# A change to a kernel

A Trainium2 kernel in raw Bass. Each change is traced through the code before it is run; then its result is given, and at the end why.

## The inputs

From the reference program:

~~~python
kernel_name = 'mk_flamingo_gated_d2_seqx_r4_4bfe82'
~~~

The reference program's inputs, by name, type and shape:

~~~text
x: float32 [4, 1024, 256]
ctx_1024: float32 [4, 77, 256]
mask_BxS2_bf0: bool [4, 77]
g_xattn: float32 [2]
g_ffn: float32 [2]
L0_xattn_Wq_c: float32 [256, 256]
L0_xattn_bq_c: float32 [256]
L0_xattn_Wk_s: float32 [256, 256]
L0_xattn_bk_s: float32 [256]
L0_xattn_Wv_s: float32 [256, 256]
L0_xattn_bv_s: float32 [256]
L0_xattn_Wq_s: float32 [256, 256]
L0_xattn_bq_s: float32 [256]
L0_xattn_Wk_c: float32 [256, 256]
L0_xattn_bk_c: float32 [256]
L0_xattn_Wv_c: float32 [256, 256]
L0_xattn_bv_c: float32 [256]
L0_xattn_Wg: float32 [256, 512]
L0_xattn_bg: float32 [256]
L0_ffn_Wr: float32 [256, 8]
L0_ffn_Wi: float32 [8, 256, 256]
L0_ffn_Wo: float32 [8, 256, 256]
L1_xattn_W: float32 [256, 256]
L1_xattn_b: float32 [256]
L1_ffn_w1_w: float32 [1024, 256]
L1_ffn_w1_s: float32 [1024]
L1_ffn_w2_w: float32 [1024, 256]
L1_ffn_w2_s: float32 [1024]
L1_ffn_h1_w: float32 [1024, 1024]
L1_ffn_h1_s: float32 [1024]
L1_ffn_h2_w: float32 [1024, 1024]
L1_ffn_h2_s: float32 [1024]
L1_ffn_w3_w: float32 [256, 1024]
L1_ffn_w3_s: float32 [256]
~~~

## The kernel

This version passes the check below. Parts that the changes do not touch are left out, as marked.

~~~python
from contextlib import ExitStack
import numpy as np
import concourse.bass as bass
from concourse import mybir
F32 = mybir.dt.float32
F32R = mybir.dt.float32r
BF16 = mybir.dt.bfloat16
I32 = mybir.dt.int32
U8 = mybir.dt.uint8
U16 = mybir.dt.uint16
ALU = mybir.AluOpType
ACT = mybir.ActivationFunctionType
X = mybir.AxisListType.X
P = 128
B, S, D, L = 4, 1024, 256, 77
KC = D // P
JT = S // P
NT = B * JT
G = 4
NG = NT // G
GN = G * P
E = 8
HID = 1024
HC = HID // P
BL = B * L
NW = (2 * KC + 2 * HC) * HID + HC * D
SLICE = 2048
REST_SLICES = (NW - HC * HID) // SLICE
NCHECK = NW // SLICE
# ... lines 30 to 33 left out
LP = 96
COLS = ["bk_s", "bq_s", "bv_s", "bv_c", "bq_c", "bk_c", "b1"]
ROWS = ["bv_s", "bg", "bv_c"]
REST = ["w1", "w2", "w3", "h1"]
# ... lines 38 to 40 left out
XUPD_A = NT
STATS_A = 2 * B + B
UP_A = NT
def program(nc, d):
    ctx = ExitStack()
    with ctx:
# ... lines 47 to 51 left out
        def place(region, name, shape, dt=F32, at=None):
            size = int(np.prod(shape[1:])) * bytes_of.get(dt, 4)
            size = -(-size // 32) * 32
            start = cursor[region] if at is None else at
# ... lines 56 to 60 left out
        x = place("x", "x_residual", [P, NT, D])
# ... lines 62 to 64 left out
        mv = place("small", "ln_mean_var", [P, NT, 2])
        veps = place("small", "ln_var_eps", [P, NT])
        rstd = place("small", "ln_rstd", [P, NT])
# ... lines 68 to 77 left out
        lowsum = place("small", "low_half_sums", [P, NCHECK])
        lowcol = place("small", "low_half_sum", [P, 1])
        flag = place("small", "weights_not_short", [1, 1])
        wexp_h = place("weights", "expert_high", [P, KC, E * D], F32R)
        wexp_l = place("weights", "expert_low", [P, KC, E * D], F32R)
        wi_at = cursor["weights"]
        wi = place("weights", "expert_in", [P, KC, E, D])
        wo_at = cursor["weights"]
        wo = place("weights", "expert_out", [P, KC, E, D])
        KT = place("weights", "keys_T", [P, KC, BL])
        QT = place("weights", "queries_T", [P, KC, BL])
        VV = place("weights", "values_and_gate", [LP, B, 2 * D])
        IT = place("weights", "interpolation_T", [LP, S])
# ... lines 91 to 100 left out
        th = place("weights", "gate_tanh", [P, 2, D])
        ssb = place("weights", "sub2char_of_tile", [P, 2, D])
        u1 = place("weights", "update", [P, 2, D])
        P1T = place("weights", "probs_T", [LP, S], at=wo_at)
        SS = place("weights", "sub2char_and_gate", [LP, B, 2 * D])
        h2_at, rest_at = room["weights"][0], wi_at
        n_h2, n_rest = HC * HID, NW - HC * HID
        h2_raw = place("weights", "mlp_h2", [P, n_h2], at=h2_at)
        h2_round = place("weights", "mlp_h2_rounded", [P, n_h2], F32R, at=h2_at)
        rest_raw = place("weights", "mlp_rest", [P, n_rest], at=rest_at)
        rest_round = place("weights", "mlp_rest_rounded", [P, n_rest], F32R, at=rest_at)
        mlp_f, mlp_r, at = {}, {}, 0
# ... lines 113 to 118 left out
        assert n_h2 * 4 <= wi_at - h2_at and n_rest % SLICE == 0 and n_h2 % SLICE == 0
# ... lines 120 to 132 left out
        yk = place("work", "context_kept", [LP, B, D + 1])
# ... lines 134 to 141 left out
        dump = place("work", "examined", [P, SLICE], BF16)
# ... lines 143 to 149 left out
        wr = place("work", "router", [P, KC, E])
        wrh = place("work", "router_high", [P, KC, E], F32R)
        wrl = place("work", "router_low", [P, KC, E], F32R)
        lgT = place("work", "logits_T", [E, GN])
        lg = place("work", "logits", [P, G, 2 * E])
        top = place("work", "top8", [P, G, E])
        want = place("work", "to_mark", [P, G, E])
        marked = place("work", "marked", [P, G, 2 * E])
        lsub = place("work", "logits_less_max", [P, G, E])
        pex = place("work", "expert_exp", [P, G, E])
# ... lines 160 to 162 left out
        pm = place("work", "expert_masked", [P, G, E])
        coef = place("work", "expert_weight", [P, 2, G, E])
# ... lines 165 to 167 left out
        PT = place("work", "probs_c_T", [LP, GN])
# ... lines 169 to 174 left out
        h2_part = place("work", "mlp_h2_slice", [P, SLICE])
# ... lines 176 to 190 left out
        ps = ctx.enter_context(nc.psum_tensor("psum", [P, 8, 512], F32))
# ... lines 192 to 197 left out
        rest_in = sem("mlp_rest_loaded")
# ... lines 199 to 203 left out
        zero_ready = sem("zero_rows_ready")
        dstep = sem("vector_step_done")
        pstep = sem("pool_step_done")
# ... lines 207 to 213 left out
        ex_ps = sem("expert_product_in_psum")
        ex_h = sem("expert_high_saved")
        ex_l = sem("expert_low_saved")
        stats = sem("ln_stats_ready")
        inv = sem("ln_rstd_ready")
# ... lines 219 to 247 left out
        th_r = sem("gate_tanh_ready")
        ss_r = sem("sub2char_of_tile_saved")
        up_r = sem("update_ready")
# ... lines 251 to 296 left out
        def of(t, i, *rest):
            return t[:, bass.ds(i, 1)].rearrange("p o c -> p (o c)")
        class Steps:
# ... lines 300 to 306 left out
            def link(self, ins):
                self.mark(ins)
                self.wait()
            def enter(self, i, per):
                self.first = self.start + self.n
                self.start, self.n, self.per = self.first + i * per, 0, per
            def leave(self, passes):
                assert self.n == self.per, (self.n, self.per)
                self.start, self.n = self.first + passes * self.per, 0
        def weave(c, tile, step):
            k = 0
            for i, f in enumerate(step):
                if i in TILE_BEFORE:
                    tile(c - 1, k)
# ... lines 321 to 326 stand in the diff
        @block.sync
        def _(sp):
            for t, n in ((ctxT, "ctxT"), (cols, "cols"), (ident, "ident"), (rows, "rows"), (ctxr, "ctx"),
                         (maskT, "maskT"), (wr, "Wr"), (sc1, "scales")):
                sp.dma_start(t[:], d[n]).then_inc(small_in, 16)
            sp.dma_start(graw[:], d["gates"].partition_broadcast(P)).then_inc(small_in, 16)
            sp.dma_start(sc3[:], d["w3_s"].partition_broadcast(P)).then_inc(small_in, 16)
            sp.wait_ge(aw1_in, 16)
            for b in range(B):
                if b == 1:
                    sp.dma_start(wi[:], d["Wi"]).then_inc(exp_in, 16)
                    sp.dma_start(wo[:], d["Wo"]).then_inc(exp_in, 16)
                sp.dma_start(x[:, b * JT:(b + 1) * JT, :], d["x"][b].rearrange("(p j) c -> p j c", p=P)
                             ).then_inc(x_in[b], 16)
# ... lines 341 to 347 stand in the diff
                sp.dma_start(h2_part[:].rearrange("p (k c) -> p k c", k=rows_k),
                             d["h2"][:, i * rows_k:(i + 1) * rows_k, :]).then_inc(part_in, 16)
                if i == 0:
                    for n in REST:
                        sp.dma_start(mlp_f[n], d[n]).then_inc(rest_in, 16)
            sp.wait_ge(y_ps, 4 * NT)
            sp.dma_start(mlp_f["h2"], d["h2"]).then_inc(h2_in, 16)
            with sp.Fori(0, NG) as n:
                sp.wait_ge(xupd, XUPD_A + G + n * G)
                src = x[:, bass.ds(n * G, G), :]
                dst = d["out"][bass.ds(n, 1)].rearrange("o p j c -> p (o j) c")
# ... lines 359 to 363 left out
        def _(pe):
            mm = pe.matmul
# ... lines 366 to 371 left out
            for n, w in enumerate(AW[:N_FIRST]):
                for m in range(KC):
                    for k in range(KC):
                        last = mm(ps[:, 2 * n + m, 0:BL], wa(w)[:, k, m * P:(m + 1) * P], ctxT[:, k, :],
# ... lines 376 to 379 left out
            for n, (w, src) in enumerate((("Wq_c", KT), ("Wk_c", QT))):
                for m in range(KC):
                    for k in range(KC):
                        last = mm(ps[:, 2 * n + m, 0:BL], wa(w)[:, k, m * P:(m + 1) * P], src[:, k, :],
# ... lines 384 to 386 left out
            for bank, src, bias in ((4, KT, "bq_c"), (5, QT, "bk_c")):
                for b in range(B):
                    for k in range(KC):
                        last = mm(ps[0:L, bank, b:b + 1], src[:, k, b * L:(b + 1) * L], col(bias, k),
# ... lines 391 to 394 left out
            for b in range(B):
# ... lines 396 to 398 left out
                for half, (src, w, bias) in enumerate(((ctxT, "Wv_sT", "bv_s"), (VT, "WgT0", "bg"))):
                    o = ps[0:L, bank, half * D:(half + 1) * D]
                    for k in range(KC):
                        mm(o, src[:, k, b * L:(b + 1) * L], wa(w)[:, k, :], start=(k == 0), stop=False)
                    last = mm(o, ones[0:1, 0:L], row(bias), start=False, stop=True)
                last.then_inc(val_ps, 1)
            pe.wait_ge(val_v, 2 * B)
            def expert(e):
# ... lines 407 to 411 left out
                for m in range(KC):
                    for k in range(KC):
                        last = mm(ps[:, e % 4, m * D:(m + 1) * D], wi[:, k, e, m * P:(m + 1) * P], wo[:, k, e, :],
                                  start=(k == 0), stop=(k == KC - 1))
                last.then_inc(ex_ps, 1)
# ... lines 417 to 422 left out
            def a_back_scores(c):
                pe.wait_ge(xT_r, (c + 1) * JT)
                pe.wait_ge(map_b, 2 * c + 2)
                for h in range(2):
                    for k in range(KC):
                        last = mm(ps[0:L, 6 + h, :], A2b[:, k, :], xnT[:, k, h * 512:(h + 1) * 512],
                                  start=(k == 0), stop=(k == KC - 1))
                last.then_inc(s2_ps, 1)
            def a_scores_T(c):
                for h in range(2):
                    for k in range(KC):
                        last = mm(ps[0:L, 4 + h, :], A1b[:, k, :], xnT[:, k, h * 512:(h + 1) * 512],
# ... lines 435 to 450 left out
            def a_pool(c):
                pe.wait_ge(p2t_v, 2 * c + 2)
                for j in range(JT):
                    last = mm(ps[0:L, 6, 0:D], P2T[:, j, :], xn[:, j, :], start=(j == 0), stop=(j == JT - 1))
# ... lines 455 to 460 left out
            def a_sub2char(c):
                pe.wait_ge(t2_v, c + 1)
                for m in range(KC):
                    for k in range(KC):
                        last = mm(ps[:, 7, m * L:(m + 1) * L], wa("Wv_cT")[:, k, m * P:(m + 1) * P], t2T[:, k, :],
                                  start=(k == 0), stop=(k == KC - 1))
                last.then_inc(st_ps, 1)
                for k in range(KC):
                    mm(ps[0:L, 6, 0:D], t2T[:, k, :], wa("Wv_cT")[:, k, :], start=(k == 0), stop=False)
                mm(ps[0:L, 6, 0:D], ones[0:1, 0:L], row("bv_c"), start=False, stop=True).then_inc(so_ps, 1)
            def a_probs_T(c):
                for q in range(2):
                    pe.wait_ge(e1n, c * JT + (q + 1) * G)
                    for j in range(G):
                        last = pe.transpose(ps[0:L, 4 + q, j * P:(j + 1) * P], E1[:, q * G + j, :], ident[:])
                    last.then_inc(p1t_ps, 1)
            def a_sub2char_gate(c):
                pe.wait_ge(st_v, 2 * c + 2)
                for m in range(KC):
                    last = mm(ps[0:L, 7, 0:D], sT[:, m, :], wa("WgT1")[:, m, :], start=(m == 0), stop=(m == KC - 1))
                last.then_inc(sg_ps, 1)
            def a_sum(b, j):
                if j == 0:
# ... lines 484 to 497 stand in the diff
            pe.wait_ge(map_v, 6)
            for k, f in enumerate(steps):
                f(0)
                for e in EXPERTS_AFTER.get(k, ()):
                    expert(e)
            pe.wait_ge(ex_l, E)
            pe.wait_ge(it_in, 16)
            pe.wait_ge(zero_ready, 4)
# ... lines 506 to 514 stand in the diff
                for j in tiles:
                    pe.wait_ge(xn_r, NT + 1 + j + G * g)
                    pe.wait_ge(xT_r, NT - 1 + j + G * g)
                    transposes(xn[:, s * G + j, :], j % 2, tp)
            def b_route_T(g, s):
                pe.wait_ge(xT_r, NT + G + G * g)
                n = 0
                for k in range(KC):
                    for a, c in ((xTh, wrh), (xTl, wrh), (xTh, wrl)):
                        last = mm(ps[0:E, 0, :], c[:, k, :], a[:, s, k, :], start=(n == 0), stop=(n == 3 * KC - 1))
                        n += 1
                last.then_inc(rt_ps, 1)
            def b_route(g):
                if not isinstance(g, int):
# ... lines 529 to 531 left out
                for j in range(G):
                    last = pe.transpose(ps[:, 1, j * E:(j + 1) * E], lgT[:, j * P:(j + 1) * P], ident[0:E, 0:E])
                last.then_inc(rb_ps, 1)
            def b_experts(g, s, i):
# ... lines 536 to 538 left out
                for k in range(KC):
                    for a, c in ((xTh, wexp_h), (xTh, wexp_l), (xTl, wexp_h)):
                        last = mm(ps[:, 4 + i % 4, :], a[:, s, k, j * P:(j + 1) * P],
# ... lines 542 to 545 left out
            def c_turn(c, before):
                if before is not None:
# ... lines 548 to 553 left out
            def c_project(c):
                pe.wait_ge(xTc_r, G * c + G)
                for m in range(KC):
                    for k in range(KC):
                        last = mm(ps[:, 2 + m, :], wa("W1T")[:, k, m * P:(m + 1) * P], xcT[:, k, :],
                                  start=(k == 0), stop=(k == KC - 1))
                    last.then_inc(xp_ps, 1)
            def c_scores_T(c, b):
                pe.wait_ge(yb_r, b + 1)
                pe.wait_ge(xp_r, 2 * c + 2)
                for k in range(KC):
                    last = mm(ps[0:L, 2, :], yTb[:, k, :], xpT[:, k, :], start=(k == 0), stop=(k == KC - 1))
# ... lines 566 to 576 left out
            def c_attend(c, b, routed):
                pe.wait_ge(pt_r, c + 1)
                if routed is not None:
                    pe.wait_ge(lg_r, routed + 1)
                for j in range(G):
                    mm(ps[:, j, 0:D + 1], PT[:, j * P:(j + 1) * P], of(yk, b), start=True, stop=True
                       ).then_inc(o_ps, 1)
            def bc_pass(g, s, c, b, before, ahead):
                steps = {}
                if ahead:
                    steps[2] = [lambda: b_turn(g + 1, 1 - s, (0, 1), before)]
                    steps[4] = [lambda: b_turn(g + 1, 1 - s, (2, 3), None)]
                    steps[6] = [lambda: b_route_T(g + 1, 1 - s)]
                    steps[9] = [lambda: b_route(g + 1)]
                if c is not None:
                    steps[5] = [lambda: c_turn(c, None if ahead else before)]
                    steps[7] = [lambda: c_project(c)]
                    steps[8] = [lambda: c_scores_T(c, b)]
                    steps.setdefault(9, []).append(lambda: c_scores(c))
                    steps[11] = [lambda: c_probs_T(c)]
# ... lines 597 to 608 stand in the diff
            bc_pass(NG - 1, 1, NG - 2, B - 1, NG - 2, False)
            c_turn(NG - 1, NG - 1)
            c_project(NG - 1)
            c_scores_T(NG - 1, B - 1)
            c_scores(NG - 1)
            c_probs_T(NG - 1)
            c_attend(NG - 1, B - 1, None)
            pe.wait_ge(xupc, 1 + NT)
            pe.wait_ge(fl_v, 1)
            mm(ps[0:1, 5, 0:1], lowcol[:], onec[:], start=True, stop=True).then_inc(fl_ps, 1)
            def stage_d(short):
                if short:
# ... lines 621 to 625 left out
                def product(o, stationary, moving, last_k, n_k, k):
                    parts = [(a, b) for a in stationary for b in moving]
                    for i, (a, b) in enumerate(parts):
                        last = mm(o, a, b, start=(k == 0 and i == 0), stop=(k == n_k - 1 and i == len(parts) - 1))
                    return last
                def turn(n):
                    for j in range(G):
                        pe.wait_ge(xn_r, 2 * NT + 1 + j + G * n)
                        pe.wait_ge(xT_r, 2 * NT - 1 + j + G * n)
                        transposes(xd[:, j, :], j % 2, tp)
                def hidden_ready(n, layer, k):
                    if short:
                        pe.wait_ge(lo_r, 3 * HC * n + HC * layer + k + 1)
                    elif layer == 0:
# ... lines 640 to 642 left out
                def group(n, ahead):
                    pe.wait_ge(xT_r, 2 * NT + G + G * n)
                    for c in range(HC):
# ... lines 646 to 648 left out
                        else:
                            pe.wait_ge(up_r, UP_A + G * n - 2 + 2 * c)
# ... lines 651 to 655 left out
                    for layer, (name, src) in enumerate((("h1", ha), ("h2", hb))):
                        if short and layer:
                            pe.wait_ge(h2_rd, n_h2 // SLICE)
# ... lines 659 to 685 left out
            with pe.Else():
                pe.wait_ge(again_in, 16 * (len(REST) + 1))
                stage_d(False)
        @block.scalar
        def _(act):
            act.dma_start(aw[:, 0:N_FIRST], d["aw"][:, 0:N_FIRST]).then_inc(aw1_in, 16)
            act.dma_start(aw[:, N_FIRST:], d["aw"][:, N_FIRST:]).then_inc(aw2_in, 16)
            act.dma_start(IT[:], d["interp"]).then_inc(it_in, 16)
            act.wait_ge(small_in, N_SMALL)
            act.activation(gt[:], graw[:], ACT.Tanh).then_inc(gate_ready, 1)
# ... lines 696 to 698 left out
            def expert(e):
                act.wait_ge(ex_ps, e + 1)
                act.activation(wexp_h[:, :, e * D:(e + 1) * D],
                               ps[:, e % 4, :].rearrange("p (m c) -> p m c", m=KC), ACT.Copy).then_inc(ex_h, 1)
            def a_turn(c, q):
                for j in range(q * G, (q + 1) * G):
                    act.wait_ge(tp, c * JT + (j + 1))
                    act.activation(xnT[:, :, j * P:(j + 1) * P],
                                   ps[:, 4 + j % 2, 0:D].rearrange("p (k c) -> p k c", k=KC), ACT.Copy
# ... lines 708 to 713 left out
            def a_exp_back(c):
                act.wait_ge(s2_b, c + 1)
                for h in range(2):
                    act.activation(P2[:, h * 512:(h + 1) * 512], ps[0:L, 6 + h, :], ACT.Exp, bias=mx2[:, 2:3],
                                   scale=1.0, accum_out=rs2[:, h:h + 1]).then_inc(p2_r, 1)
            def a_exp(c):
                for j in range(JT):
                    if j % G == 0:
                        act.wait_ge(nm_r, 2 * c + (j // G + 1))
                    act.activation(E1[:, j, :], ps[:, 4 + j // G, (j % G) * L:(j % G + 1) * L], ACT.Exp,
                                   bias=nm1[:, j:j + 1], scale=1.0, accum_out=rs1[:, j:j + 1]).then_inc(e1_r, 1)
            def a_probs_T(c):
                for q in range(2):
                    act.wait_ge(p1t_ps, 2 * c + (q + 1))
                    act.activation(P1T[0:L, q * GN:(q + 1) * GN], ps[0:L, 4 + q, :], ACT.Copy).then_inc(p1t_v, 1)
            def a_sum(b, j):
                q = j % 2
# ... lines 731 to 738 stand in the diff
                     a_exp, nothing, nothing, nothing, a_probs_T, nothing]
            for k, f in enumerate(steps):
                if k == 9:
                    act.wait_ge(zero_ready, 4)
                f(0)
                for e in EXPERTS_AFTER.get(k, ()):
# ... lines 745 to 752 stand in the diff
                               accum_out=lowsum[:, bass.ds(column, 1)]).then_inc(ck_r, 1)
                act.wait_ge(ck_r, before + 1)
            def rest_slice(i, before):
                part = slice(i * SLICE, (i + 1) * SLICE) if isinstance(i, int) else bass.ds(i * SLICE, SLICE)
                examine(rest_raw[:, part], i, before)
                act.activation(rest_round[:, part], rest_raw[:, part], ACT.Copy).then_inc(rd_r, 1)
            def h2_slice(i, before):
                act.wait_ge(part_in, 16 * i + 16)
                examine(h2_part[:], REST_SLICES + i, before)
            def b_high(g, s, tiles):
                for j in tiles:
                    act.wait_ge(tp, NT + 1 + j + G * g)
                    act.activation(xTh[:, s, :, j * P:(j + 1) * P],
                                   ps[:, j % 2, 0:D].rearrange("p (k c) -> p k c", k=KC), ACT.Copy
                                   ).then_inc(xh_r, 1)
            def b_logits(g):
                act.wait_ge(rt_ps, g + 1)
                act.activation(lgT[:], ps[0:E, 0, :], ACT.Copy).then_inc(rt_s, 1)
            def b_exp(g):
                act.wait_ge(lg_r, g + 1)
                act.activation(pex[:], lsub[:], ACT.Exp).then_inc(ee_r, 1)
            def c_turn(c):
                for j in range(G):
                    act.wait_ge(tpc, 1 + j + G * c)
                    act.activation(xcT[:, :, j * P:(j + 1) * P],
                                   ps[:, 2 + j % 2, 0:D].rearrange("p (k c) -> p k c", k=KC), ACT.Copy).then_inc(xTc_r, 1)
# ... lines 779 to 786 left out
            def c_exp(c):
                act.wait_ge(mc_r, c + 1)
                for j in range(G):
                    act.activation(EC[:, j, :], ps[:, 3, j * L:(j + 1) * L], ACT.Exp, bias=nmc[:, j:j + 1],
                                   scale=1.0).then_inc(ec_r, 1)
            def c_probs_T(c):
                act.wait_ge(pt_ps, c + 1)
                act.activation(PT[0:L, :], ps[0:L, 2, :], ACT.Copy).then_inc(pt_r, 1)
            def bc_pass(g, s, c, b):
                if g is not None:
                    b_high(g, s, range(G))
                if c is not None:
                    c_turn(c)
                if g is not None:
                    b_logits(g)
                if c is not None:
                    c_project(c)
                    c_scores_T(c, b)
                    c_exp(c)
                    c_probs_T(c)
# ... lines 807 to 823 stand in the diff
            act.activation(flag[:], ps[0:1, 5, 0:1], ACT.Copy).then_inc(fl_r, 1)
            def stage_d(short):
                def turn(n):
                    for j in range(G):
                        act.wait_ge(tp, 2 * NT + 1 + j + G * n)
                        dst, done = (xdT_h, xh_r) if short else (xdT_f, xT_r)
                        act.activation(dst[:, :, j * P:(j + 1) * P],
                                       ps[:, j % 2, 0:D].rearrange("p (k c) -> p k c", k=KC), ACT.Copy
                                       ).then_inc(done, 1)
                def high(c, full, part, ready, count):
                    if short:
                        act.wait_ge(ready, count)
                        act.activation(part[:, c, :], full[:, c, :], ACT.Copy).then_inc(hi_r, 1)
                def group(n, ahead):
                    for c in range(HC):
                        act.wait_ge(d1_ps, HC * n + c + 1)
                        act.activation(ha_f[:, c, :], ps[:, 2 + 2 * (c % 2), :], ACT.Silu,
                                       scale=sc1[:, 0, c:c + 1]).then_inc(sil_r, 1)
# ... lines 842 to 844 left out
                    for layer, (full, part) in enumerate(((hb_f, hb_h), (ha_f, ha_h))):
                        for c in range(HC):
                            q = 2 * HC * n + HC * layer + c + 1
                            act.wait_ge(d2_ps, q)
                            act.activation(full[:, c, :], ps[:, 6 + c % 2, :], ACT.Gelu,
                                           scale=sc1[:, 2 + layer, c:c + 1]).then_inc(g_r, 1)
# ... lines 851 to 861 left out
            with act.Else():
                act.wait_ge(rd_r, REST_SLICES)
                act.wait_ge(h2_rd, n_h2 // SLICE)
                for n in REST + ["h2"]:
# ... lines 866 to 868 left out
        def _(dve):
            st = Steps(dve, dstep)
            def wait_alone(s, value):
                if not isinstance(value, int):
# ... lines 873 to 877 left out
            def measure(tile, k):
                st.mark(dve.bn_stats(stat[:, k, :], of(x, tile)))
            def aggregate(t0, n, k, done):
                steps_alone()
                for j in range(n):
                    st.mark(dve.bn_aggr(agg[:, k + j, :], stat[:, k + j, :]))
                steps_alone()
                dve.tensor_copy(mv[:, bass.ds(t0, n), :], agg[:, k:k + n, :]).then_inc(done, 1)
            def normalise(tile, dst, done=xn_r):
                dve.tensor_scalar(dst, of(x, tile), mv[:, bass.ds(tile, 1), 0:1].rearrange("p o c -> p (o c)"),
                                  rstd[:, bass.ds(tile, 1)], ALU.subtract, ALU.mult).then_inc(done, 1)
# ... lines 889 to 893 left out
            dve.memset(VV[64:LP], 0.0).then_inc(zero_ready, 1)
            dve.memset(yk[64:LP], 0.0).then_inc(zero_ready, 1)
            dve.wait_ge(zero_ready, 2)
            dve.wait_ge(small_in, N_SMALL)
            dve.wait_ge(gate_ready, 1)
            st.link(dve.tensor_scalar(gh[:], gt[:, 0:1], 0.5, None, ALU.mult))
            st.link(dve.tensor_scalar(sc3[:], sc3[:], gt[:, 3:4], None, ALU.mult))
            st.link(dve.tensor_scalar(keep[:], maskT[:], -1.0, 1.0, ALU.mult, ALU.add))
# ... lines 902 to 906 left out
            for n, (dst, bias) in enumerate(((KT, "bk_s"), (QT, "bq_s"), (VT, "bv_s"))):
# ... lines 908 to 911 left out
            def batch_stats(b):
                dve.wait_ge(x_in[b], 16)
                for j in range(JT):
                    measure(b * JT + j, j)
                aggregate(b * JT, JT, 0, stats)
            batch_stats(0)
            for n, dst in enumerate((A1, A2)):
# ... lines 919 to 921 left out
            for n, (bank, dst) in enumerate(((4, c1), (5, c2))):
                dve.wait_ge(map_ps, 5 + n)
                dve.tensor_scalar(dst[:], ps[0:L, bank, 0:B], SCALE, None, ALU.mult).then_inc(map_v, 1)
            for b in range(B):
                dve.wait_ge(val_ps, b + 1)
                dve.tensor_scalar(VV[0:L, b, 0:D], ps[0:L, 6 + b % 2, 0:D], gh[0:L, 0:1], None, ALU.mult
                                  ).then_inc(val_v, 1)
                dve.tensor_copy(VV[0:L, b, D:2 * D], ps[0:L, 6 + b % 2, D:2 * D]).then_inc(val_v, 1)
            def expert(e):
                dve.wait_ge(ex_h, e + 1)
                dve.tensor_tensor(wexp_l[:, :, e * D:(e + 1) * D], ps[:, e % 4, :].rearrange("p (m c) -> p m c", m=KC),
                                  wexp_h[:, :, e * D:(e + 1) * D].bitcast(F32), ALU.subtract).then_inc(ex_l, 1)
            dve.wait_ge(map_v, 6)
            def a_start(c):
                st.mark(dve.tensor_copy(c1b[:], c1[:, bass.ds(c, 1)]))
                st.wait()
                dve.tensor_copy(A1b[:], A1[:, :, bass.ds(c * L, L)]).then_inc(map_b, 1)
                dve.tensor_copy(A2b[:], A2[:, :, bass.ds(c * L, L)]).then_inc(map_b, 1)
                for j in range(JT):
                    normalise(c * JT + j, xn[:, j, :])
            def a_max_back(c):
                dve.wait_ge(s2_ps, c + 1)
                st.link(dve.tensor_reduce(mx2[:, 0:1], ps[0:L, 6:8, :], mybir.AxisListType.XY, ALU.max))
                st.link(dve.tensor_scalar(mx2[:, 1:2], mx2[:, 0:1], c2[:, bass.ds(c, 1)], None, ALU.add))
                dve.tensor_tensor(mx2[:, 2:3], c2[:, bass.ds(c, 1)], mx2[:, 1:2], ALU.subtract).then_inc(s2_b, 1)
# ... lines 947 to 952 left out
            def a_probs_back_T(c):
# ... lines 954 to 957 left out
                st.link(dve.tensor_tensor(rs2[:, 2:3], rs2[:, 0:1], rs2[:, 1:2], ALU.add))
                st.link(dve.reciprocal(rs2[:, 3:4], rs2[:, 2:3]))
            def a_pool(c):
                for q in range(2):
                    dve.wait_ge(e1_r, c * JT + (q + 1) * G)
                    st.link(dve.reciprocal(ri1[:, q * G:(q + 1) * G], rs1[:, q * G:(q + 1) * G]))
# ... lines 964 to 970 left out
            def a_sub2char(c):
                dve.wait_ge(st_ps, c + 1)
                for m in range(KC):
                    dve.tensor_scalar(sT[:, m, :], ps[:, 7, m * L:(m + 1) * L], col("bv_c", m), None, ALU.add
                                      ).then_inc(st_v, 1)
                dve.wait_ge(so_ps, c + 1)
                dve.tensor_scalar(SS[0:L, bass.ds(c, 1), 0:D].rearrange("p o c -> p (o c)"), ps[0:L, 6, 0:D],
                                  gh[0:L, 0:1], None, ALU.mult).then_inc(so_v, 1)
            def a_sub2char_gate(c):
                dve.wait_ge(sg_ps, c + 1)
                dve.tensor_copy(SS[0:L, bass.ds(c, 1), D:2 * D].rearrange("p o c -> p (o c)"), ps[0:L, 7, 0:D]
                                ).then_inc(sg_v, 1)
            def a_sum(b, j):
                q = j % 2
# ... lines 985 to 1002 stand in the diff
            steps = [nothing, nothing, a_max_back, nothing, a_max, a_probs_back_T, a_pool, a_pooled_T,
                     a_sub2char, nothing, a_sub2char_gate]
# ... lines 1005 to 1020 stand in the diff
                a_start(c)
                weave(c, a_sum, steps)
                a_sum_end(c - 1)
            st.leave(B - 1)
            st.link(dve.tensor_copy(wrh[:], wr[:]))
            st.link(dve.tensor_tensor(wrl[:], wr[:], wrh[:].bitcast(F32), ALU.subtract))
            dve.memset(lg[:, 0:2, :], FAR).then_inc(y_free, 1)
            dve.memset(lg[:, 2:4, :], FAR).then_inc(y_free, 1)
            dve.memset(want[:, 0:2, :], FAR).then_inc(y_free, 1)
            dve.memset(want[:, 2:4, :], FAR).then_inc(y_free, 1)
            dve.wait_ge(y_free, 4)
            def b_norm(g, s, tiles):
                dve.wait_ge(tp, NT - G + G * g)
# ... lines 1034 to 1042 stand in the diff
                    t = slice(j * P, (j + 1) * P)
                    dve.tensor_tensor(xTl[:, s, :, t], ps[:, j % 2, 0:D].rearrange("p (k c) -> p k c", k=KC),
                                      xTh[:, s, :, t].bitcast(F32), ALU.subtract).then_inc(xT_r, 1)
            def b_route(g, s):
                dve.wait_ge(rb_ps, g + 1)
                st.mark(dve.tensor_copy(lg[:, :, 0:E], ps[:, 1, 0:G * E].rearrange("p (j e) -> p j e", j=G)))
                steps_alone()
                for j in range(G):
                    st.mark(dve.max(top[:, j, :], lg[:, j, 0:E]))
                st.wait()
                dve.tensor_tensor(lsub[:], lg[:, :, 0:E], top[:, :, 0:1].broadcast_to([P, G, E]), ALU.subtract
                                  ).then_inc(lg_r, 1)
# ... lines 1055 to 1059 left out
                st.link(dve.tensor_reduce(sme[:], pex[:], X, ALU.add))
                st.mark(dve.scalar_tensor_tensor(pm[:], marked[:, :, 0:E], TAKEN, pex[:], ALU.is_ge, ALU.mult))
                st.link(dve.reciprocal(rie[:], sme[:]))
                st.link(dve.tensor_scalar(rig[:], rie[:], gt[:, 2:3], None, ALU.mult))
                st.link(dve.tensor_tensor(coef[:, s], pm[:], rig[:].unsqueeze(2).broadcast_to([P, G, E]), ALU.mult))
            def b_add(g, s, m):
                for h in range(2):
                    for i in (2 * m, 2 * m + 1):
# ... lines 1068 to 1074 left out
                        ins = dve.scalar_tensor_tensor(of(x, G * g + j), ps[:, 4 + i % 4, h * D:(h + 1) * D],
                                                       coef[:, s, j, e:e + 1], of(x, G * g + j), ALU.mult, ALU.add)
# ... lines 1077 to 1080 left out
            def b_measure(g, half):
                wait_alone(y_free, 4 * G * g + 4 + (half + 1) * E)
                for j in (2 * half, 2 * half + 1):
                    measure(G * g + j, j)
            def b_end(g):
                b_measure(g, 1)
                aggregate(G * g, G, 0, stats)
            def c_batch(b):
                st.link(dve.tensor_copy(mcolb[:], mcol[:, bass.ds(b, 1)]))
                dve.tensor_copy(yTb[:], ypT[:, :, bass.ds(b * L, L)]).then_inc(yb_r, 1)
            def c_norm(c):
                dve.wait_ge(inv, INV_A + 1 + c)
# ... lines 1093 to 1098 left out
            def c_update(c):
                dve.wait_ge(o_ps, G * c + G)
                st.link(dve.reciprocal(ric[:], ps[:, 0:G, D:D + 1].rearrange("p j o -> p (j o)")))
                for j in range(G):
                    t = G * c + j
                    dve.scalar_tensor_tensor(of(x, t), ps[:, j, 0:D], ric[:, j:j + 1], of(x, t),
                                             ALU.mult, ALU.add).then_inc(xupc, 1)
                for j in range(G):
                    wait_alone(xupc, 2 + G * c + j)
                    measure(G * c + j, G + j)
                aggregate(G * c, G, G, stats_c)
            def bc_pass(g, s, c, b, ahead):
                steps = {m: [] for m in range(G * E // 4)}
                if ahead:
                    b_norm(g + 1, 1 - s, (0, 1))
                    steps[0].append(lambda: b_low(g + 1, 1 - s, (0, 1)))
                    steps[2].append(lambda: b_low(g + 1, 1 - s, (2, 3)))
                    steps[5].append(lambda: b_route(g + 1, 1 - s))
                if c is not None:
                    b_end(c)
                if ahead:
                    b_norm(g + 1, 1 - s, (2, 3))
                if c is not None:
                    steps[1].append(lambda: c_norm(c))
                    if b is not None:
                        steps[1].append(lambda: c_batch(b))
                    steps[4].append(lambda: c_max(c))
                    steps[6].append(lambda: c_update(c))
# ... lines 1127 to 1140 stand in the diff
                bc_pass(2 * i + 2, 0, 2 * i + 1, None, True)
            st.leave(NG // 2 - 1)
            bc_pass(NG - 1, 1, NG - 2, B - 1, False)
            b_end(NG - 1)
            c_norm(NG - 1)
            c_max(NG - 1)
            c_update(NG - 1)
            dve.wait_ge(ck_r, NCHECK)
            dve.tensor_reduce(lowcol[:], lowsum[:], X, ALU.add).then_inc(fl_v, 1)
            def stage_d(short):
                def norm(n):
                    for j in range(G):
                        normalise(G * n + j, xd[:, j, :])
                def low_turn(n):
                    if short:
                        for j in range(G):
                            dve.wait_ge(xh_r, NT + G * n + j + 1)
                            t = slice(j * P, (j + 1) * P)
                            dve.tensor_tensor(xdT_l[:, :, t], ps[:, j % 2, 0:D].rearrange("p (k c) -> p k c", k=KC),
                                              xdT_h[:, :, t].bitcast(F32), ALU.subtract).then_inc(xT_r, 1)
                def low(c, full, part, rest, n_high):
                    if short:
                        dve.wait_ge(hi_r, n_high)
                        dve.tensor_tensor(rest[:, c, :], full[:, c, :], part[:, c, :].bitcast(F32), ALU.subtract
                                          ).then_inc(lo_r, 1)
                def update(n, j):
                    dve.wait_ge(d4_ps, G * n + j + 1)
                    dve.wait_ge(xupd, XUPD_A - 1 + j + G * n)
                    dve.tensor_tensor(ud[:, j % 2, :], ps[:, 2 + j, 0:D], sc3[:], ALU.mult).then_inc(up_r, 1)
                def group(n, ahead):
# ... lines 1171 to 1177 left out
                    for layer, (full, part, rest) in enumerate(((hb_f, hb_h, hb_l), (ha_f, ha_h, ha_l))):
# ... lines 1179 to 1199 left out
            with dve.Else():
                stage_d(False)
        @block.gpsimd
        def _(pool):
            st = Steps(pool, pstep)
            def invert(t0, n, n_stats, ready=stats, done=inv):
                pool.wait_ge(ready, n_stats)
                v = mv[:, bass.ds(t0, n), 1:2].rearrange("p t o -> p (t o)")
                st.link(pool.tensor_tensor(veps[:, bass.ds(t0, n)], v, eps_t[:, 0:n], ALU.add))
                pool.tensor_tensor(rstd[:, bass.ds(t0, n)], veps[:, bass.ds(t0, n)], half_t[:, 0:n], ALU.pow
                                   ).then_inc(done, 1)
# ... lines 1211 to 1216 stand in the diff
                    pool.wait_ge(up_r, b * JT + (j + 1))
                    xt = of(x, b * JT + j)
                    pool.tensor_tensor(xt, xt, u1[:, j % 2, :], ALU.add).then_inc(xupd, 1)
                    if j == JT - 2:
                        invert(b * JT, G, 2 * b + B + 1)
                invert(b * JT + G, G, 2 * b + B + 2)
            st.leave(B)
            invert(0, G, STATS_A + 1)
            with pool.Fori(1, NG) as g:
                st.enter(g - 1, 2)
                invert(G * g - G, G, g, stats_c, inv_c)
                invert(G * g, G, STATS_A + 1 + g)
            st.leave(NG - 1)
            invert(NT - G, G, NG, stats_c, inv_c)
            pool.wait_ge(h2_in, 16)
            for i in range(n_h2 // SLICE):
                part = slice(i * SLICE, (i + 1) * SLICE)
                pool.tensor_copy(h2_round[:, part], h2_raw[:, part]).then_inc(h2_rd, 1)
            with pool.Fori(0, NG) as n:
                for j in range(G):
                    pool.wait_ge(up_r, UP_A + 1 + G * n + j)
                    xt = of(x, G * n + j)
# ... lines 1239 to 1241 left out
BC_STEPS = 2 * (1 + G + 1 + G + 5 + G * E // 2 + 2 * G + 1 + 2 * G) + 1
def interpolation():
# ... lines 1244 to 1248 left out
    m = np.zeros((LP, S), np.float32)
    np.add.at(m, (lo, np.arange(S)), 1 - w)
    np.add.at(m, (hi, np.arange(S)), w)
    return np.ascontiguousarray(m.reshape(LP, P, JT).transpose(0, 2, 1).reshape(LP, S))
def kernel(**inputs):
# ... lines 1254 to 1269 left out
    arrays = {
# ... lines 1271 to 1283 left out
        "Wi": np.ascontiguousarray(a["L0_ffn_Wi"].transpose(2, 0, 1).reshape(KC, P, E, D).transpose(1, 0, 2, 3)),
        "Wo": np.ascontiguousarray(a["L0_ffn_Wo"].transpose(1, 0, 2).reshape(KC, P, E, D).transpose(1, 0, 2, 3)),
# ... lines 1286 to 1296 left out
~~~

## The check

Each version is built for the chip and then run in the instruction-level simulator with its race detector on. The run must end, and the outputs must be finite and agree with the reference within bounds. A version can fail by a data race, a semaphore race, a deadlock, NaN or inf, wrong values, a read of memory that it has not written, or a refusal by the build. The simulator fills memory that was never written with NaN and refuses most reads of bytes that still belong to an earlier tile.

## Change 1, to the kernel above

~~~diff
--- before.py
+++ after.py
@@ -321,6 +321,8 @@
                     k += 1
                 f(c)
             assert k == JT
+        def sum_banks(b, j):
+            return (j % 2, 2 + j % 2) if not isinstance(b, int) else (2, 3)
         def pair_of(i):
             return 2 * (i // E) + i % 2, i % E // 2
         block = ctx.enter_context(nc.Block())
@@ -341,7 +343,7 @@
             sp.wait_ge(fin, NT)
             sp.wait_ge(th_r, NT)
             sp.wait_ge(xupd, NT)
-            for i, examined in enumerate((0, 1, 3, 6)):
+            for i, examined in enumerate((0, 1, 4, 7)):
                 if i:
                     sp.wait_ge(ck_r, examined)
                 rows_k = SLICE // HID
@@ -484,14 +486,16 @@
                     pe.wait_ge(p1t_v, 2 * b + 2)
                     pe.wait_ge(so_v, b + 1)
                     pe.wait_ge(sg_v, b + 1)
-                if j >= 2:
+                if isinstance(b, int):
+                    pe.wait_ge(up_r, b * JT + j)
+                elif j >= 2:
                     pe.wait_ge(up_r, b * JT + (j - 1))
                 t = slice(j * P, (j + 1) * P)
-                q = j % 2
-                mm(ps[:, q, :], P1T[:, t], of(VV, b), start=True, stop=False)
-                mm(ps[:, q, D:2 * D], IT[:, t], SS[:, bass.ds(b, 1), D:2 * D].rearrange("p o c -> p (o c)"),
+                first, second = sum_banks(b, j)
+                mm(ps[:, first, :], P1T[:, t], of(VV, b), start=True, stop=False)
+                mm(ps[:, first, D:2 * D], IT[:, t], SS[:, bass.ds(b, 1), D:2 * D].rearrange("p o c -> p (o c)"),
                    start=False, stop=True)
-                mm(ps[:, 2 + q, 0:D], IT[:, t], SS[:, bass.ds(b, 1), 0:D].rearrange("p o c -> p (o c)"),
+                mm(ps[:, second, 0:D], IT[:, t], SS[:, bass.ds(b, 1), 0:D].rearrange("p o c -> p (o c)"),
                    start=True, stop=True).then_inc(fin, 1)
             steps = [lambda c: a_turn(c, 0), lambda c: a_turn(c, 1), a_back_scores, a_scores_T, a_scores,
                      a_probs_back_T, a_pool, a_pooled_T, a_sub2char, a_probs_T, a_sub2char_gate]
@@ -506,9 +510,6 @@
             with pe.Fori(1, B) as c:
                 weave(c, a_sum, steps)
                 pe.wait_ge(up_r, c * JT)
-            for j in range(JT):
-                a_sum(B - 1, j)
-            pe.wait_ge(up_r, B * JT)
             def b_turn(g, s, tiles, before):
                 if before is not None:
                     pe.wait_ge(xupc, 1 + G * before)
@@ -597,12 +598,15 @@
                     steps[13] = [lambda: c_attend(c, b, g + 1 if ahead else None)]
                 for i in range(G * E // 2):
                     b_experts(g, s, i)
+                    if c is None and i % 2 == 0:
+                        a_sum(B - 1, i // 2)
                     for step in steps.get(i, ()):
                         step()
             b_turn(0, 0, range(G), None)
             b_route_T(0, 0)
             b_route(0)
             bc_pass(0, 0, None, None, None, True)
+            pe.wait_ge(up_r, NT)
             with pe.Fori(0, NG // 2 - 1) as i:
                 bc_pass(2 * i + 1, 1, 2 * i, i, 2 * i, True)
                 bc_pass(2 * i + 2, 0, 2 * i + 1, i, 2 * i + 1, True)
@@ -731,8 +735,9 @@
                 act.wait_ge(fin, b * JT + (j + 1))
                 if j >= 2:
                     act.wait_ge(up_r, b * JT + (j - 1))
-                act.activation(ssb[:, q, :], ps[:, 2 + q, 0:D], ACT.Copy).then_inc(ss_r, 1)
-                act.activation(th[:, q, :], ps[:, q, D:2 * D], ACT.Tanh, scale=0.5).then_inc(th_r, 1)
+                first, second = sum_banks(b, j)
+                act.activation(ssb[:, q, :], ps[:, second, 0:D], ACT.Copy).then_inc(ss_r, 1)
+                act.activation(th[:, q, :], ps[:, first, D:2 * D], ACT.Tanh, scale=0.5).then_inc(th_r, 1)
             def nothing(c):
                 pass
             steps = [lambda c: a_turn(c, 0), lambda c: a_turn(c, 1), nothing, a_scores_T, a_exp_back,
@@ -745,8 +750,6 @@
                     expert(e)
             with act.Fori(1, B) as c:
                 weave(c, a_sum, steps)
-            for j in range(JT):
-                a_sum(B - 1, j)
             def examine(raw, column, before):
                 low = raw.bitcast(U16).rearrange("p (n h) -> p n h", h=2)[:, :, 0:1]
                 act.activation(dump[:], low.rearrange("p n o -> p (n o)"), ACT.Copy,
@@ -807,17 +810,27 @@
                 if g is not None:
                     b_exp(g)
             bc_pass(0, 0, None, None)
-            bc_pass(1, 1, None, None)
-            h2_slice(0, 0)
+            a_sum(B - 1, 0)
+            b_high(1, 1, (0, 1))
+            a_sum(B - 1, 1)
+            b_high(1, 1, (2, 3))
+            a_sum(B - 1, 2)
+            b_logits(1)
+            for j in (3, 4, 5):
+                a_sum(B - 1, j)
+            b_exp(1)
+            a_sum(B - 1, 6)
+            a_sum(B - 1, 7)
             act.wait_ge(zero_ready, 5)
-            act.wait_ge(rest_in, 16 * len(REST))
             with act.Fori(0, NG // 2 - 1) as i:
                 bc_pass(2 * i + 2, 0, 2 * i, i)
+                h2_slice(i, 3 * i)
+                bc_pass(2 * i + 3, 1, 2 * i + 1, i)
+                act.wait_ge(rest_in, 16 * len(REST))
                 rest_slice(2 * i, 3 * i + 1)
-                h2_slice(i + 1, 3 * i + 2)
-                bc_pass(2 * i + 3, 1, 2 * i + 1, i)
-                rest_slice(2 * i + 1, 3 * i + 3)
+                rest_slice(2 * i + 1, 3 * i + 2)
             bc_pass(None, None, NG - 2, B - 1)
+            h2_slice(n_h2 // SLICE - 1, NCHECK - 2)
             rest_slice(REST_SLICES - 1, NCHECK - 1)
             bc_pass(None, None, NG - 1, B - 1)
             act.wait_ge(fl_ps, 1)
@@ -985,18 +998,18 @@
                 dve.wait_ge(th_r, b * JT + (j + 1))
                 if j >= 2:
                     wait_alone(xupd, b * JT + (j - 1))
-                st.link(dve.tensor_tensor(u1[:, q, :], ps[:, q, 0:D], ssb[:, q, :], ALU.subtract))
+                st.link(dve.tensor_tensor(u1[:, q, :], ps[:, sum_banks(b, j)[0], 0:D], ssb[:, q, :], ALU.subtract))
                 st.link(dve.scalar_tensor_tensor(u1[:, q, :], th[:, q, :], 1.0, u1[:, q, :], ALU.add, ALU.mult))
                 dve.scalar_tensor_tensor(u1[:, q, :], ssb[:, q, :], 2.0, u1[:, q, :], ALU.mult, ALU.add
                                          ).then_inc(up_r, 1)
                 if j >= 2:
-                    measure(b * JT + (j - 2), j - 2)
+                    measure(b * JT + (j - 2), G + (j - 2) % G)
                 if j == G + 1:
-                    aggregate(b * JT, G, 0, stats)
+                    aggregate(b * JT, G, G, stats)
             def a_sum_end(b):
                 for i in range(JT - 2, JT):
                     wait_alone(xupd, b * JT + (i + 1))
-                    measure(b * JT + i, i)
+                    measure(b * JT + i, G + i % G)
                 aggregate(b * JT + G, G, G, stats)
             def nothing(c):
                 pass
@@ -1005,16 +1018,13 @@
             dve.wait_ge(inv, 1)
             a_start(0)
             for k, f in enumerate(steps):
-                if k == 5:
-                    dve.wait_ge(ex_ps, E)
-                    dve.memset(P1T[64:LP], 0.0).then_inc(zero_ready, 1)
-                    dve.memset(SS[64:LP], 0.0).then_inc(zero_ready, 1)
+                if k == 8:
                     dve.wait_ge(zero_ready, 4)
                 f(0)
                 for e in EXPERTS_AFTER.get(k, ()):
                     expert(e)
-                if k in (3, 8, 9):
-                    batch_stats({3: 1, 8: 2, 9: 3}[k])
+                if k in (0, 1, 3):
+                    batch_stats({0: 1, 1: 2, 3: 3}[k])
             dve.wait_ge(inv, B)
             with dve.Fori(1, B) as c:
                 st.enter(c - 1, A_STEPS)
@@ -1034,9 +1044,6 @@
                 for j in tiles:
                     normalise(G * g + j, xn[:, s * G + j, :])
             b_norm(0, 0, range(G))
-            for j in range(JT):
-                a_sum(B - 1, j)
-            a_sum_end(B - 1)
             def b_low(g, s, tiles):
                 for j in tiles:
                     dve.wait_ge(xh_r, G * g + j + 1)
@@ -1127,14 +1134,17 @@
                 steps[3].append(lambda: b_measure(g, 0))
                 for m in range(G * E // 4):
                     b_add(g, s, m)
+                    if c is None:
+                        a_sum(B - 1, m)
                     for step in steps[m]:
                         step()
             dve.memset(PT[64:LP], 0.0).then_inc(zero_ready, 1)
             dve.wait_ge(zero_ready, 5)
             b_low(0, 0, range(G))
             b_route(0, 0)
+            bc_pass(0, 0, None, None, True)
+            a_sum_end(B - 1)
             dve.wait_ge(inv, INV_A)
-            bc_pass(0, 0, None, None, True)
             with dve.Fori(0, NG // 2 - 1) as i:
                 st.enter(i, BC_STEPS)
                 bc_pass(2 * i + 1, 1, 2 * i, i, True)
@@ -1211,6 +1221,12 @@
             pool.wait_ge(const_ready, 3)
             for b in range(B):
                 invert(b * JT, JT, b + 1)
+            pool.wait_ge(ex_ps, E)
+            pool.wait_ge(inv, B)
+            pool.memset(P1T[64:LP], 0.0).then_inc(zero_ready, 1)
+            pool.wait_ge(zero_ready, 3)
+            pool.memset(SS[64:LP], 0.0).then_inc(zero_ready, 1)
+            pool.wait_ge(zero_ready, 4)
             with pool.Fori(0, B) as b:
                 st.enter(b, 2)
                 for j in range(JT):
~~~

### Trace

1. Hunks in order.
- `sum_banks`: PSUM pair `(j % 2, 2 + j % 2)` for a register b, `(2, 3)` for an int.
- SP: `ck_r` thresholds for reloading `h2_part` become 0, 1, 4, 7.
- PE `a_sum`: pair from `sum_banks`; for an int b it waits `up_r` b*JT+j.
- PE: the last batch's sums leave the gap before stage B and enter the pass with `c is None`, after even i; `up_r` NT is awaited after that pass.
- ACT `a_sum`: same banks. The last batch's sums are mixed with group 1's `b_high`, `b_logits`, `b_exp`; the slice order in the loop changes.
- DVE: `u1` operand bank; `stat`/`agg` slots 4..7; `P1T` and `SS` memsets removed, `zero_ready` 4 awaited at k 8; `batch_stats` moved to k 0, 1, 3; sums inside `bc_pass`; `inv` INV_A awaited after it.
- Pool: memsets of `P1T[64:LP]`, `SS[64:LP]`, with waits on `ex_ps`, `inv`, `zero_ready`.

2. Which form does each caller get? In the Fori loops `tile(c - 1, k)` passes an expression, so 0..3 alternate as before. `a_sum(B - 1, j)` passes 3, an int, so banks 2 and 3 on PE, ACT and DVE alike. The name is defined in `program` ahead of every block.

3. Are banks 2 and 3 single-buffered safely? j=0: PE waits `up_r` 24; j=3: 27; j=7: 31. `up_r` 24+j is raised by DVE's last write of `u1` in sum j-1, which follows the linked read of bank 2 and a wait on `th_r`, itself raised after ACT read bank 3 and then bank 2. So every reader has left before PE writes. ACT and DVE do not read bank 2 together, because DVE waits `th_r`. The two products into bank 2 keep start/accumulate order, and bank 3 has its own start.

4. Who else uses 2 and 3 in that pass? `b_turn`, `b_route_T` and `b_route` use 0 and 1; `b_experts` uses `4 + i % 4`. `c_turn` and `c_project` use 2 and 3 but only with c set, after `pe.wait_ge(up_r, NT)`.

5. The removed `up_r` B*JT wait also protected banks 0 and 1 for `b_turn(0, ...)`. The loop's last `pe.wait_ge(up_r, c * JT)` with c=3 is 24, which covers sums 0..23, and the last eight no longer touch 0 or 1.

6. Banks 4..7 lose the `p1t_v` wait that stood ahead of `b_experts(0, 0, 0)`; it now comes just after it. Could bank 4 still be under ACT's `a_probs_T(3)`? `b_route_T(0, 0)` waits `xT_r` NT+G, raised by `b_low`, which waits `xh_r` from `b_high(0)`, and that follows `a_probs_T(3)` on ACT. The Trainium skill's TensorE page calls the ACT and DVE queues strict FIFO. DVE's reads of 6 and 7 precede its own `b_low`. Closed by that chain.

7. Deadlock, by hand. PE: E0, S0, E1, E2, S1, T(0,1), E3, E4, S2, T(2,3), E5, E6, S3, RT, E7, E8, S4, E9, R, E10, S5 and on to S7, E15. DVE: `b_norm(1)`, A0 (E0, E1), U0, low(0,1), A1 (E2, E3), U1, A2, U2, low(2,3), A3, U3, A4, U4, A5, U5, `b_route(1)`, A6, U6, A7, U7. ACT: s0, high(0,1), s1, high(2,3), s2, logits, s3, s4, s5, exp, s6, s7.
- S1 needs U0, which needs A0 and s0: E1 precedes S1. T(0,1) then releases high, low.
- A1 needs E3, after T(0,1). S2 needs U1; s1 needs S1 and follows high(0,1). T(2,3) follows S2 and needs low of tiles 0 and 1, done at m=0.
- S3 needs U2; s2 follows high(2,3) after T(2,3). RT needs low(2,3) at m=2. A3 needs E7 after RT; s3 needs logits after RT.
- S5 needs U4; s5 precedes exp, and exp needs `lg_r` from `b_route(1)` after U5; R came after E9. s6 follows exp.
No cycle among the printed waits. The waits at the head of `b_experts` are left out.

8. Pool in that stretch: at j=6 it waits `stats` 2*3+4+1 = 11. DVE has 4 + 6 = 10 before and posts 11 at j=5, before U6. `a_sum_end(3)` posts 12 after `xupd` 31 and 32, both raised after `up_r` alone plus the satisfied invert. Then `invert(0, G, 13)` awaits `b_end(0)`. The order 11, 12, 13 keeps each count with its own tiles.

9. Stat slots: `b_measure(0, 0)` fills 0 and 1, to be aggregated in the loop. Sums use G + (j-2)%G: tiles 0..3 to 4..7, aggregated at j=5, then tiles 4..7 to the same slots. The rewrite of slot 4 at j=6 follows the `steps_alone()` after `bn_aggr`. `agg` is rewritten after a later `steps_alone()`, behind the `mv` copy in the FIFO. The count of marks per trip is unchanged, so `A_STEPS` still matches.

10. `b_norm(1, ...)` now runs before `inv` INV_A. Who orders `rstd` of tiles 4..7? Pool writes them at the end of trip b=0, before every `xupd` of batch 1, and DVE waited `xupd` 24 in `a_sum_end(2)`. Their `mv` is DVE's own, aggregated in batch 0. Tiles 24..31 are normalised only much later.

11. Pool memsets: `P1T` lies over `wo`; `ex_ps` E says every expert product has read it. ACT's first write of rows 0..76 waits `zero_ready` 4 at k 9, DVE's write of `SS` waits it at k 8, PE before its loop. Could Pool's increments satisfy DVE's early `wait_ge(zero_ready, 2)`? Pool passes its inverts only after `stats`, which DVE posts after that wait. The fifth increment, DVE's, follows its own wait for 4. Is `ex_ps` E reachable with DVE held at k 8? Previously it was awaited at k 5, so fewer DVE steps sufficed; `batch_stats(3)` at k 3 is also earlier than 8.

12. Slices: NW = 22528, NCHECK 11, REST_SLICES 7, four h2 slices, three trips. `ck_r` before: 0,1,2; 3,4,5; 6,7,8; then 9 and 10, total 11. h2 slices finish at 1, 4, 7, exactly SP's thresholds. `rest_in` 64 is awaited ahead of the first rest slice. SP's DMAs still start after `fin`, `th_r` and `xupd` reach NT, so `P1T`, `SS`, `IT`, `VV` and `u1` are finished with.

13. The `PT` memset now precedes the last sums. PE has issued all of stage A by DVE's `sg_ps` wait, and the sums' operands are in "weights" while `PT` is in "work". The region offsets are partly left out, though nothing printed puts the two together.

14. No fault was found. The riskiest new access is PE's rewriting of banks 2 and 3 inside the first expert pass; `pe.wait_ge(up_r, b * JT + j)` closes it, and `pe.wait_ge(up_r, NT)` guards the later users. The forecast is a pass, with residual doubt over the omitted waits and placements.

Verdict before the run: it passes the check (chance of passing: 83 in 100).

### Result

The version passed the check.

## Why change 1 passed

A near version failed with a data race:

~~~text
RaceCondition: Serialization hazard (Pool instruction with Q7 core 4 writing SBUF partitions 64-79 then Pool instruction with Q7 core 0 writing SBUF partitions 64-79): the earlier instruction is Pool instruction #13 and engine Pool is only synchronized with Pool instructions through #12 when the current instruction issues; two Q7 cores both reading, or both writing, the same 16 SBUF partitions at the same time can corrupt data and hang the Pool engine (seen on trn2 hardware). Make the Pool engine wait for the earlier instruction's completion before it issues the current one.
Earlier instruction:
[cut]
~~~

From that version to this one:

~~~diff
--- before.py
+++ after.py
@@ -1223,6 +1223,9 @@
                 invert(b * JT, JT, b + 1)
             pool.wait_ge(ex_ps, E)
+            pool.wait_ge(inv, B)
             pool.memset(P1T[64:LP], 0.0).then_inc(zero_ready, 1)
+            pool.wait_ge(zero_ready, 3)
             pool.memset(SS[64:LP], 0.0).then_inc(zero_ready, 1)
+            pool.wait_ge(zero_ready, 4)
             with pool.Fori(0, B) as b:
                 st.enter(b, 2)
~~~

The change passes because each moved access keeps an ordering line. The easiest place to break was the pair of memsets moved to Pool. The near version had only `pool.wait_ge(ex_ps, E)` there, which orders PE's products, not Pool's own earlier instructions.

The rule comes from the message: Pool must wait for an earlier instruction's completion before issuing one in which a different Q7 core also reads, or also writes, the same 16 partitions. Cores are counted from the operand's start partition. So a memset on `[64:LP]` uses core 0 on partitions 64-79, while a full-height `invert` uses core 4 there. The last `invert` ends in `pool.tensor_tensor(rstd..., ALU.pow)`, which only increments `inv`; it is likely the message's Pool instruction #13.

`pool.wait_ge(inv, B)` waits for all four inverts before the first memset. `pool.wait_ge(zero_ready, 3)` and `pool.wait_ge(zero_ready, 4)` then complete each memset before the next Pool instruction, the last one ahead of full-height work in the loop. The message shows only the need for `pool.wait_ge(inv, B)`. No run tests the two `zero_ready` waits one by one, and the rule does not ask for the one between the memsets, since both start at partition 64 and so use the same cores.

The last batch's sums are held by `pe.wait_ge(up_r, b * JT + j)` on banks 2 and 3, and by `pe.wait_ge(up_r, NT)` before those banks' next users.

On a chip. No chip run of this version is shown, and a pass in the simulator leaves that open.

The trace in hindsight. The forecast was right. Steps 3 to 7 decided the PSUM and deadlock questions. Step 11 treated the Pool memsets only as a matter of `wo` overlap and counts; it did not test Pool against itself, so the new `inv` and `zero_ready` waits went unexplained, and step 14 ranked another access as riskiest.

Step 13's "PE has issued all of stage A by DVE's `sg_ps` wait" holds only with the last sums left out, which its preceding sentence sets apart: a_sum(3, j) is issued later, inside `bc_pass`. For those sums the step rests on their operands lying in "weights" and `PT` in "work".

Steps 7 and 13 rested on left-out lines (the head of `b_experts`, region offsets), as did step 9's `A_STEPS`. The pass settles those doubts in the simulator only.

To carry over. When a memset that starts at a partition other than 0 moves onto Pool beside full-height Pool work that also writes those partitions, check that Pool waits for its own earlier instruction's completion on both sides, directly or through another engine, since cores are counted from each operand's start partition.
